# A change to a kernel

A Trainium2 kernel in Tile for eight cores. Each change is traced through the code before it is run; then its result is given, and at the end why.

## The inputs

From the reference program:

~~~python
kernel_name = 'mk_adaln_d1_jaxref_r8_9a4510'
~~~

The reference program's inputs, by name, type and shape, before any split over the cores:

~~~text
L0_attn_x: bfloat16 [8, 512, 128]
L0_attn_norm_w: bfloat16 [128]
L0_attn_Wq: bfloat16 [64, 128]
L0_attn_Wk: bfloat16 [64, 128]
L0_attn_Wv: bfloat16 [64, 128]
L0_attn_wi_w: bfloat16 [1, 128]
L0_attn_wi_b: bfloat16 [1]
L0_attn_wf_w: bfloat16 [1, 128]
L0_attn_wf_b: bfloat16 [1]
L0_attn_Wo: bfloat16 [64, 128]
L0_attn_bo: bfloat16 [64]
L0_attn_Wout: bfloat16 [128, 64]
L0_ffn_Wr: bfloat16 [128, 8]
L0_ffn_br: bfloat16 [8]
L0_ffn_W1: bfloat16 [8, 128, 256]
L0_ffn_b1: bfloat16 [8, 256]
L0_ffn_W2: bfloat16 [8, 256, 128]
L0_ffn_b2: bfloat16 [8, 128]
L0_c: bfloat16 [8, 128]
L0_wmod: bfloat16 [128, 768]
~~~

## The kernel

This version passes the check below.

~~~python
from concourse import mybir
from concourse.libnrt import logical_to_physical_core_id, PhysicalAddress, get_dma_mask_from_physical
BF = mybir.dt.bfloat16
F32 = mybir.dt.float32
ET = mybir.EngineType
AF = mybir.ActivationFunctionType
OP = mybir.AluOpType
KAPPA = 0.25
def input_shard_spec():
    a = ("core_a", "core_b", "hbm")
    return {"L0_attn_x": (a, None, None), "L0_c": (a, None)}
ORDER = (
    38, 3, 26, 31, 37, 4, 0, 5, 1022, 6, 1024, 39, 1025, 1023, 7, 27, 28, 40, 8, 1035, 1001, 50, 57, 82, 9, 41, 84, 83, 42, 85, 10, 93, 86, 43, 91,
    87, 61, 11, 44, 94, 88, -13, 48, 90, 51, 53, 46, 55, 1089, 58, 1033, 12, 45, 1062, 92, 34, -3, 49, 36, 54, 95, 47, 32, 56, 59, 30, 52, 100, 63,
    13, 60, 29, 96, -1, 101, 69, 1078, 14, 97, 70, 1002, 1098, 2099, -1, 65, 102, 15, 1079, -5, 123, 16, 66, -1, 124, 103, 1081, 71, 104, 105, 107,
    106, 80, 17, -1, 156, 72, 67, 125, 108, 109, 18, 68, 64, 73, 110, 1157, -8, 127, 19, 161, 126, 1074, 130, 129, 75, 128, 1162, 111, 20, -2, 205,
    158, 131, 132, 76, 206, 1160, 159, -2, 166, 113, 21, 133, 172, 112, 167, 209, 218, 168, 173, 121, 134, 115, 219, 114, 116, 117, 163, 170, 1210,
    169, 164, 171, 135, 1165, 120, 118, 119, 175, 136, 222, 176, 174, 138, 122, 142, 139, 140, 208, 144, 145, 141, 1077, -2, 150, 207, 177, -1, 151,
    137, 148, 1223, 211, 180, 220, 143, 146, 181, 212, 147, 152, -1, 185, 178, 213, 179, 186, 214, 1182, -8, 202, -1, 203, 1329, 187, 231, 188, 215,
    216, 1319, 1189, 234, -3, 193, 183, 232, 217, 194, 235, 184, 190, 195, 233, 149, 1334, 270, 191, 221, 204, 236, 271, 1326, 224, 153, 192, 323,
    -1, 154, 237, 1273, 199, 225, 200, 155, 1333, 238, 226, 239, 196, 201, 1321, 240, 197, 241, 1320, 272, 274, 275, 242, 1327, 243, 198, 244, 1277,
    245, 282, 247, 246, 279, 1276, 1330, 248, 283, -22, 278, 249, 1332, 227, 280, -4, 284, 250, 1318, -1, 228, 229, 252, 281, 1331, 253, 230, -3,
    254, 1328, -1, 255, 285, 1322, 256, -4, 286, 287, 1325, -2, 335, 288, 257, 258, 336, 289, 1324, 343, 259, 260, 344, 290, 337, 351, 261, 291, 352,
    292, 262, 345, -3, 367, 263, 368, 264, 295, 353, -2, 375, 1265, 376, 296, 293, 267, 369, 268, 266, 383, 294, 384, 1269, 297, 377, 370, 1346, 399,
    359, 400, 360, 354, 298, 374, 385, 373, 372, 300, 371, 355, 356, 301, 357, 361, 358, 302, 1338, 378, 349, 350, 347, 303, 386, 391, 392, 304, 382,
    381, 390, 1393, 387, 389, 1362, 305, 306, 435, 339, 403, 380, 307, 419, 308, 427, 420, 309, 398, 436, 310, 421, 340, 411, 311, 365, 312, 363,
    412, 348, 437, 1313, 404, 314, 428, 315, 316, 405, 341, 342, 379, 1317, 396, 364, 388, 395, 413, 397, 366, 451, 438, 1406, 443, 468, 429, 467,
    401, 452, 459, 402, 460, 453, 441, 439, 422, 444, 440, 1414, 442, 430, 407, 461, 408, 424, 426, 423, 454, 410, 425, 445, 434, 433, 462, 431, 432,
    456, 409, 455, 458, 457, 446, 466, 416, 418, 463, 415, 417, 465, 447, 449, 450, 448, 464, 469, 470,
)
class _Rec:
    def __init__(self, ops, *engines):
        self._ops, self._engines = ops, engines
    def __getattr__(self, meth):
        def call(*a, **kw):
            kw.pop("link", None)
            self._ops.append([lambda e=e: getattr(e, meth)(*a, **kw) for e in self._engines])
            return len(self._ops) - 1
        return call
def kernel(tc, ins, outs):
    nc = tc.nc
    I = {k.replace("L0_attn_", "").replace("L0_ffn_", "").replace("L0_", ""): v[:] for k, v in ins.items()}
    out = outs[0]
    with tc.sbuf_pool(name="sb", bufs=1) as sb, tc.psum_pool(name="ps", bufs=1) as ps:
        def t_(name, shape, dt=BF):
            return sb.tile(shape, dt, name=name)
        B = [ps.tile([128, 512], F32, name=f"bk{i}") for i in range(8)]
        ops = []
        V, S, G, T, SP = (_Rec(ops, r) for r in (nc.vector, nc.scalar, nc.gpsimd, nc.tensor, nc.sync))
        VG = _Rec(ops, nc.vector, nc.gpsimd)
        engines = {"V": nc.vector, "S": nc.scalar, "G": nc.gpsimd}
        def pair(*alts):
            ops.append([lambda x=x: getattr(engines[x[0]], x[1])(**x[2]) for x in alts])
            return len(ops) - 1
        def copy(out, in_):
            return pair(("S", "copy", dict(out=out, in_=in_)), ("V", "tensor_copy", dict(out=out, in_=in_)))
        def mul(out, in_, k):
            return pair(("S", "mul", dict(out=out, in_=in_, mul=k)), ("V", "tensor_scalar", dict(out=out, in0=in_, scalar1=k, scalar2=None, op0=OP.mult)))
        def bank(i, lo, shape, dt=F32):
            n = 1
            for s in shape[1:]:
                n *= s
            b = B[i][:]
            if dt == BF:
                b = b.bitcast(BF)
                lo = 2 * lo
            v = b[0:shape[0], lo:lo + n]
            if len(shape) == 3:
                v = v.rearrange("p (a b) -> p a b", a=shape[1])
            return v
        nc.scalar.preload_act_table_set("natural_log_exp_and_others")
        xs = t_("xs", [128, 2, 2, 128])
        cin = t_("cin", [128, 1])
        wmod = t_("wmod", [128, 768])
        wq = t_("wq", [64, 128]); wk = t_("wk", [64, 128])
        wvo = t_("wvo", [128, 128])
        wout = t_("wout", [128, 64])
        nw = t_("nw", [128, 1]); wif = t_("wif", [128, 2])
        bor = t_("bor", [128, 64]); bfr = t_("bfr", [128, 1])
        wr = t_("wr", [128, 8]); br1 = t_("br1", [128, 8]); b1r = t_("b1r", [128, 2048])
        w1 = t_("w1", [128, 8, 256]); w2 = t_("w2", [128, 16, 128])
        b2r = t_("b2r", [128, 128])
        VG.memset(b2r[:], 0.0)
        VG.memset(b1r[:], 0.0)
        VG.memset(br1[:], 0.0)
        SP.dma_start(out=xs[:].rearrange("p h c m -> p h (c m)"), in_=I["x"][0].rearrange("(h p c) m -> p h (c m)", h=2, c=2))
        SP.dma_start(out=cin[:], in_=I["c"].rearrange("o m -> m o"), allow_slow_non_contiguous=True)
        SP.dma_start(out=wmod[:], in_=I["wmod"])
        SP.dma_start(out=nw[:], in_=I["norm_w"].unsqueeze(1), allow_slow_non_contiguous=True)
        SP.dma_start(out=wif[:, 0:1], in_=I["wi_w"].rearrange("o m -> m o"), allow_slow_non_contiguous=True)
        SP.dma_start(out=wif[:, 1:2], in_=I["wf_w"].rearrange("o m -> m o"), allow_slow_non_contiguous=True)
        SP.dma_start(out=wq[:], in_=I["Wq"])
        SP.dma_start(out=wk[:], in_=I["Wk"])
        SP.dma_start(out=wvo[0:64, :], in_=I["Wv"])
        SP.dma_start(out=wvo[64:128, :], in_=I["Wo"])
        SP.dma_start(out=bfr[:], in_=I["wf_b"].partition_broadcast(128))
        SP.dma_start(out=w1[:], in_=I["W1"].rearrange("e m f -> m e f"))
        SP.dma_start(out=bor[:], in_=I["bo"].partition_broadcast(128))
        SP.dma_start(out=wout[:], in_=I["Wout"])
        SP.dma_start(out=b1r[0:1, :], in_=I["b1"].rearrange("(o e) f -> o (e f)", o=1))
        SP.dma_start(out=w2[:], in_=I["W2"].rearrange("e (i k) h -> (e i) k h", i=16))
        SP.dma_start(out=wr[:], in_=I["Wr"])
        SP.dma_start(out=br1[0:1, :], in_=I["br"].unsqueeze(0))
        SP.dma_start(out=b2r[0:128:16, :], in_=I["b2"])
        dm = t_("dm", [128, 256])
        VG.memset(dm[:], 0.0)
        onesb = t_("onesb", [128, 128])
        VG.memset(onesb[:], 1.0)
        ident32 = t_("ident32", [128, 128], F32)
        ones32 = t_("ones32", [128, 128], F32)
        VG.memset(ones32[:], 1.0)
        epsl = t_("epsl", [128, 1], F32); VG.memset(epsl[:], 1e-5)
        epsr = t_("epsr", [128, 1], F32); VG.memset(epsr[:], 1e-6)
        G.affine_select(out=ident32[:], in_=ones32[:], pattern=[[1, 128]], compare_op=OP.is_equal, fill=0.0, base=0, channel_multiplier=-1)
        ident = t_("ident", [128, 128])
        G.affine_select(out=ident[:], in_=onesb[:], pattern=[[1, 128]], compare_op=OP.is_equal, fill=0.0, base=0, channel_multiplier=-1)
        strict = t_("strict", [128, 128])
        G.affine_select(out=strict[:], in_=onesb[:], pattern=[[1, 128]], compare_op=OP.is_gt, fill=0.0, base=0, channel_multiplier=-1)
        incl = t_("incl", [128, 128])
        G.affine_select(out=incl[:], in_=onesb[:], pattern=[[1, 128]], compare_op=OP.is_ge, fill=0.0, base=0, channel_multiplier=-1)
        negbig = t_("negbig", [128, 256], F32)
        VG.memset(negbig[:], -3.0e38)
        tt1 = t_("tt1", [128, 4], F32)
        G.iota(out=tt1[:].rearrange("p (h c) -> p h c", h=2), pattern=[[256, 2], [1, 2]], base=1, channel_multiplier=2, allow_small_or_imprecise_dtypes=True)
        k1 = t_("k1", [128, 128])
        VG.memset(k1[:], 0.0)
        VG.memset(k1[0:1, :], 1.0 / (128.0 * KAPPA))
        woX = t_("woX", [65, 129])
        VG.memset(woX[:], 0.0)
        VG.memset(woX[64:65, 128:129], 1.0)
        oT = [t_(f"oT{h}", [65, 256]) for h in range(2)]
        ob = t_("ob", [128, 4, 128])
        VG.memset(ob[:], 1.0)
        wog = t_("wog", [128, 128])
        VG.memset(wog[:, 64:128], 0.0)
        small = B[0]
        modc_ps = small[:, 0:6]
        wrr_ps = small[:, 64:72]
        zr_ps = [bank(2 + h, 256, [128, 2, 2]) for h in range(2)]
        F_ps = [bank(2 + h, 264, [128, 2]) for h in range(2)]
        ss_ps = [bank(2 + h, 272, [128, 2]) for h in range(2)]
        yv = [B[1][:, 0:256].rearrange("p (a b) -> p a b", a=2), B[0][:, 256:512].rearrange("p (a b) -> p a b", a=2)]
        MM = dict(skip_group_check=True)
        for b in (0, 1):
            T.matmul(B[b][:], dm[:, 0:128], dm[:].unsqueeze(1).to_broadcast([128, 2, 256]), start=True, stop=True, **MM)
        ce = t_("ce", [128, 1], F32); cr = t_("cr", [128, 1], F32)
        sl = t_("sl", [128, 2])
        S.activation(ce[:], cin[:], AF.Exp, scale=-1.0)
        V.tensor_scalar(out=ce[:], in0=ce[:], scalar1=1.0, scalar2=None, op0=OP.add)
        V.reciprocal(out=cr[:], in_=ce[:])
        V.tensor_scalar(out=sl[:, 0:1], in0=cin[:], scalar1=cr[:], scalar2=None, op0=OP.mult)
        V.scalar_tensor_tensor(out=sl[:, 1:2], in0=cin[:], scalar=cr[:], in1=sl[:, 0:1], op0=OP.mult, op1=OP.subtract)
        for i in range(6):
            for hl in range(2):
                T.matmul(modc_ps[:, i:i + 1], wmod[:, i * 128:(i + 1) * 128], sl[:, hl:hl + 1], start=False, stop=False, **MM)
            if i in (1, 4):
                T.matmul(modc_ps[:, i:i + 1], ident[:], onesb[:, 0:1], start=False, stop=True, **MM)
        modc = t_("modc", [128, 6], F32)
        V.tensor_copy(modc[:], modc_ps)
        sa_c, ca1_c, sb_c, cb1_c = modc[:, 0:1], modc[:, 1:2], modc[:, 3:4], modc[:, 4:5]
        nwf = t_("nwf", [128, 1], F32)
        VG.tensor_copy(nwf[:], nw[:])
        wz = t_("wz", [128, 2, 2])
        VG.tensor_scalar(out=wz[:, 0], in0=wif[:], scalar1=nwf[:], scalar2=None, op0=OP.mult)
        V.scalar_tensor_tensor(out=wz[:, 1], in0=wif[:], scalar=nwf[:], in1=wz[:, 0], op0=OP.mult, op1=OP.subtract)
        bfT = t_("bfT", [128, 4], F32)
        G.tensor_tensor(out=bfT[:], in0=tt1[:], in1=bfr[:].to_broadcast([128, 4]), op=OP.mult)
        gt_ps = bank(4, 0, [128, 128])
        T.matmul(gt_ps, wq[:], wk[:], start=True, stop=True, **MM)
        gt = t_("gt", [128, 128])
        V.tensor_scalar(out=gt[:], in0=gt_ps, scalar1=nwf[:], scalar2=1.0 / 64.0, op0=OP.mult, op1=OP.mult)
        wvo_ps = bank(5, 0, [128, 128], BF)
        T.transpose(wvo_ps, wvo[:], ident[:])
        wvoT = t_("wvoT", [128, 128])
        mul(wvoT[:], wvo_ps, nwf[:])
        gcol = t_("gcol", [128, 2], F32); sg = t_("sg", [128, 2], F32)
        gab = t_("gab", [128, 2], F32)
        VG.tensor_scalar(out=sg[:], in0=modc[:, 2:6:3], scalar1=0.0, scalar2=2.0, op0=OP.is_ge, op1=OP.mult)
        VG.tensor_scalar(out=sg[:], in0=sg[:], scalar1=-1.0, scalar2=None, op0=OP.add)
        VG.tensor_tensor(out=gab[:], in0=modc[:, 2:6:3], in1=sg[:], op=OP.mult)
        VG.tensor_scalar(out=gab[:], in0=gab[:], scalar1=0.25, scalar2=None, op0=OP.max)
        VG.tensor_tensor(out=gcol[:], in0=gab[:], in1=sg[:], op=OP.mult)
        dga = t_("dga", [128, 128])
        VG.tensor_scalar(out=dga[:], in0=ident[:], scalar1=gcol[:, 0:1], scalar2=None, op0=OP.mult)
        gb_r = t_("gb_r", [128, 128], F32)
        gbp = bank(6, 0, [128, 128])
        T.transpose(gbp, gcol[:, 1:2].to_broadcast([128, 128]), ident32[:])
        copy(gb_r[:], gbp)
        VG.tensor_scalar(out=wog[:, 0:64], in0=wout[:], scalar1=gcol[:, 0:1], scalar2=None, op0=OP.mult)
        vcol = t_("vcol", [128, 1], F32); vb = t_("vb", [128, 1])
        VG.tensor_scalar(out=vcol[:], in0=cb1_c, scalar1=-1.0 / 128.0, scalar2=None, op0=OP.mult)
        VG.tensor_scalar(out=vcol[:], in0=sb_c, scalar1=1.0 / (128.0 * KAPPA), scalar2=vcol[:], op0=OP.mult, op1=OP.add)
        VG.tensor_copy(vb[:], vcol[:])
        amat = t_("amat", [128, 128])
        VG.tensor_scalar(out=amat[:], in0=ident[:], scalar1=cb1_c, scalar2=vcol[:], op0=OP.mult, op1=OP.add)
        w1p = t_("w1p", [128, 2048])
        w1f = w1[:].rearrange("p e f -> p (e f)")
        def fold(n):
            wp = bank((6, 7, 6, 7)[n], 0, [128, 512])
            T.matmul(wp, amat[:], w1f[:, 512 * n:512 * n + 512], start=True, stop=False, **MM)
            T.matmul(wp, k1[:], b1r[:, 512 * n:512 * n + 512], start=False, stop=True, **MM)
            copy(w1p[:, 512 * n:512 * n + 512], wp)
        wrp = t_("wrp", [128, 8])
        def fold_router():
            T.matmul(wrr_ps, vb[:].to_broadcast([128, 128]), wr[:], start=False, stop=False, **MM)
            T.matmul(wrr_ps, k1[:], br1[:], start=False, stop=True, **MM)
            V.scalar_tensor_tensor(out=wrp[:], in0=wr[:], scalar=cb1_c, in1=wrr_ps, op0=OP.mult, op1=OP.add)
        hT = t_("hT", [128, 4, 128])
        u = t_("u", [128, 512])
        vE = t_("vE", [128, 4, 65]); vEA = t_("vEA", [128, 2, 65])
        r_ = t_("r_", [128, 4], F32); rho = t_("rho", [128, 4], F32); r2 = t_("r2", [128, 4], F32); nr = t_("nr", [128, 4], F32)
        lnm = t_("lnm", [128, 4], F32)
        a_ = t_("a_", [128, 4], F32); q_ = t_("q_", [128, 4], F32)
        z_ = t_("z_", [128, 4, 2], F32)
        zh = t_("zh", [128, 2, 4])
        M = [t_(f"M{h}", [128, 256], F32) for h in range(2)]
        r0 = t_("r0", [128, 4, 128], F32)
        x1 = [t_(f"x1{h}", [128, 2, 128], F32) for h in range(2)]
        Sm = [t_(f"Sm{h}", [128, 2, 256]) for h in range(2)]
        mine = [t_(f"mine{h}", [128, 2, 128]) for h in range(2)]
        gat = [t_(f"gat{h}", [128, 7, 2, 128]) for h in range(2)]
        def norm(h, src, nm):
            st = t_(f"st{nm}{h}", [128, 2, 6], F32); mv = t_(f"mv{nm}{h}", [128, 2, 2], F32)
            for c in range(2):
                V.bn_stats(out=st[:, c], in_=src[:, c])
                V.bn_aggr(out=mv[:, c], in_=st[:, c])
            ln = t_(f"ln{nm}{h}", [128, 2], F32); rs = t_(f"rs{nm}{h}", [128, 2], F32)
            S.activation(ln[:], mv[:, :, 1], AF.Ln, bias=epsl[:])
            S.activation(rs[:], ln[:], AF.Exp, scale=-0.5)
            xn = t_(f"xn{nm}{h}", [128, 2, 128], F32)
            nmr = t_(f"nmr{nm}{h}", [128, 2], F32)
            V.scalar_tensor_tensor(out=nmr[:], in0=mv[:, :, 0], scalar=-1.0, in1=rs[:], op0=OP.mult, op1=OP.mult)
            for c in range(2):
                a, b = rs[:, c:c + 1], nmr[:, c:c + 1]
                pair(("V", "tensor_scalar", dict(out=xn[:, c], in0=src[:, c], scalar1=mv[:, c, 0:1], scalar2=a, op0=OP.subtract, op1=OP.mult)),
                              ("S", "activation", dict(out=xn[:, c], in_=src[:, c], func=AF.Identity, scale=a, bias=b)),
                              ("G", "tensor_scalar", dict(out=xn[:, c], in0=src[:, c], scalar1=a, scalar2=b, op0=OP.mult, op1=OP.add)))
            return xn
        def hTh(h):
            return hT[:, 2 * h:2 * h + 2].rearrange("p a b -> p (a b)")
        xns = [norm(h, xs[:, h], "a") for h in range(2)]
        for h in range(2):
            J = slice(2 * h, 2 * h + 2)
            xT = bank(2 + h, 0, [128, 256])
            for c in range(2):
                T.transpose(xT[:, c * 128:(c + 1) * 128], xns[h][:, c], ident32[:])
            pair(("V", "tensor_scalar", dict(out=hTh(h), in0=xT, scalar1=ca1_c, scalar2=sa_c, op0=OP.mult, op1=OP.add)),
                 ("S", "activation", dict(out=hTh(h), in_=xT, func=AF.Identity, scale=ca1_c, bias=sa_c)))
            hsq = t_(f"hsq{h}", [128, 2, 128])
            hq = hsq[:].rearrange("p a b -> p (a b)")
            pair(("S", "activation", dict(out=hq, in_=hTh(h), func=AF.Square)), ("V", "tensor_tensor", dict(out=hq, in0=hTh(h), in1=hTh(h), op=OP.mult)))
            for c in range(2):
                j = 2 * h + c
                for hl in range(2):
                    T.matmul(zr_ps[h][:, c], hT[:, j], wz[:, hl], start=(c == 0 and hl == 0), stop=(hl == 1), **MM)
            for c in range(2):
                T.matmul(ss_ps[h][:, c:c + 1], hsq[:, c], onesb[:, 0:1], start=(c == 0), stop=True, **MM)
            S.activation(lnm[:, J], ss_ps[h], AF.Ln, bias=epsr[:], scale=1.0 / 128.0)
            S.activation(r_[:, J], lnm[:, J], AF.Exp, scale=-0.5)
            rb = r_[:, J].unsqueeze(2)
            V.tensor_tensor(out=zh[:, 0, J], in0=zr_ps[h][:, :, 1], in1=r_[:, J], op=OP.mult)
            V.tensor_tensor(out=z_[:, J], in0=zr_ps[h], in1=rb.to_broadcast([128, 2, 2]), op=OP.mult)
            V.tensor_tensor(out=zh[:, 1, J], in0=z_[:, J, 1], in1=zh[:, 0, J], op=OP.subtract)
            for hl in range(2):
                zf = lambda j, n: zh[:, hl, j:j + 1].to_broadcast([128, n])
                T.matmul(F_ps[h], incl[:], zf(2 * h, 2), start=(hl == 0), stop=False, **MM)
                if h:
                    for c in range(2):
                        T.matmul(F_ps[h], onesb[:], zf(c, 2), start=False, stop=False, **MM)
                T.matmul(F_ps[h][:, 1:2], incl[:], zf(2 * h + 1, 1), start=False, stop=False, **MM)
                T.matmul(F_ps[h][:, 0:1], strict[:], zf(2 * h + 1, 1), start=False, stop=(hl == 1), **MM)
            VG.tensor_tensor(out=q_[:, J], in0=z_[:, J, 0], in1=bfT[:, J], op=OP.subtract)
            V.tensor_tensor(out=a_[:, J], in0=q_[:, J], in1=F_ps[h], op=OP.subtract)
        for h in range(2):
            abc = bank(2 + h, 0, [128, 256])
            for c in range(2):
                T.transpose(abc.rearrange("p (q c) -> p c q", c=2)[:, c], a_[:, 2 * h + c:2 * h + c + 1].to_broadcast([128, 128]), ident32[:])
            V.tensor_tensor_scan(M[h][:], abc, negbig[:], -3.0e38 if h == 0 else M[0][:, 255:256], OP.max, OP.max)
        for h in range(2):
            J = slice(2 * h, 2 * h + 2)
            u_ps = bank(4 + h, 0, [128, 256])
            T.matmul(u_ps, gt[:], hTh(h), start=True, stop=True, **MM)
            mul(u[:, 256 * h:256 * h + 256], u_ps, nwf[:])
            S.activation(r2[:, J], lnm[:, J], AF.Exp, scale=-1.0)
            S.activation(rho[:, J], lnm[:, J], AF.Exp, scale=0.5)
            VG.tensor_scalar(out=nr[:, J], in0=r_[:, J], scalar1=-1.0, scalar2=None, op0=OP.mult)
        r0p = bank(7, 0, [128, 4, 128])
        for j in range(4):
            T.matmul(r0p[:, j], hT[:, j], dga[:], start=(j == 0), stop=False, **MM)
            T.matmul(r0p[:, j], ident[:], xs[:, j // 2, j % 2], start=False, stop=True, **MM)
        copy(r0[:].rearrange("p a b -> p (a b)"), r0p.rearrange("p a b -> p (a b)"))
        for h in range(2):
            s_ps = bank(6 + h, 0, [128, 2, 256])
            for c in range(2):
                T.matmul(s_ps[:, c], hT[:, 2 * h + c], u[:, 256 * h:256 * h + 256], start=True, stop=True, **MM)
            copy(Sm[h][:].rearrange("p a b -> p (a b)"), s_ps.rearrange("p a b -> p (a b)"))
            for c in range(2):
                v = Sm[h][:, c].rearrange("p (c q) -> p c q", c=2)
                G.affine_select(out=v, in_=v, pattern=[[1, 2], [2, 128]], compare_op=OP.is_ge, fill=0.0, base=-c, channel_multiplier=-2)
        wo_ps = bank(6, 0, [128, 128], BF)
        T.transpose(wo_ps, wog[:], ident[:])
        copy(woX[0:64, 0:128], wo_ps[0:64])
        hk = t_("hk", [128, 2, 128])
        hk_ps = bank(6, 0, [128, 2, 128])
        for j in range(2):
            T.matmul(hk_ps[:, j], hT[:, j], ident[:], start=True, stop=True, **MM)
        copy(hk[:], hk_ps)
        for n in range(4):
            fold(n)
        fold_router()
        ot = t_("ot", [128, 4, 64], F32)
        for h in range(2):
            J = slice(2 * h, 2 * h + 2)
            vo = bank(4 + h, 0, [128, 2, 128])
            for c in range(2):
                T.matmul(vo[:, c], hT[:, 2 * h + c], wvoT[:], start=True, stop=True, **MM)
            for c in range(2):
                j = 2 * h + c
                V.scalar_tensor_tensor(out=ot[:, j], in0=vo[:, c, 64:128], scalar=nr[:, j:j + 1], in1=bor[:], op0=OP.mult, op1=OP.subtract)
            V.tensor_tensor(out=vE[:, J, 0:64], in0=vo[:, :, 0:64], in1=r2[:, J].unsqueeze(2).to_broadcast([128, 2, 64]), op=OP.mult)
            VG.tensor_copy(vE[:, J, 64], r_[:, J])
            VG.tensor_scalar(out=ot[:, J], in0=ot[:, J], scalar1=40.0, scalar2=None, op0=OP.min)
            S.activation(ot[:, J], ot[:, J], AF.Exp)
            S.activation(ot[:, J], ot[:, J], AF.Ln, bias=1.0)
            S.activation(ob[:, J, 0:64], ot[:, J], AF.Exp, scale=-1.0)
            oT_ps = bank(4 + h, 256, [128, 256], BF)
            for c in range(2):
                T.transpose(oT_ps[:, c * 128:(c + 1) * 128], ob[:, 2 * h + c], ident[:])
            copy(oT[h][:], oT_ps[0:65])
        cA = M[0][:, 255:256]
        ncA = t_("ncA", [128, 1], F32); eA = t_("eA", [128, 2], F32); EB = t_("EB", [128, 2, 128]); uEB = t_("uEB", [128, 256]); sta = t_("sta", [128, 65])
        h2 = [t_(f"h2{h}", [128, 256]) for h in range(2)]
        Gs = [t_(f"Gs{h}", [128, 256]) for h in range(2)]
        gs = [t_(f"gs{h}", [128, 2], F32) for h in range(2)]
        def core(h):
            J = slice(2 * h, 2 * h + 2)
            Mv = M[h][:].rearrange("p (q c) -> p c q", c=2)
            D = t_(f"D{h}", [128, 2, 2, 128])
            Pm = t_(f"P{h}", [128, 2, 256])
            if h:
                VG.tensor_scalar(out=ncA[:], in0=cA, scalar1=-1.0, scalar2=None, op0=OP.mult)
                S.activation(eA[:], a_[:, 0:2], AF.Exp, bias=ncA[:])
                S.activation(EB[:], Mv, AF.Exp, bias=cA, scale=-1.0)
                VG.tensor_tensor(out=vEA[:], in0=vE[:, 0:2], in1=eA[:].unsqueeze(2).to_broadcast([128, 2, 65]), op=OP.mult)
                st_ps = bank(3, 256, [128, 65])
                for j in range(2):
                    T.matmul(st_ps, hk[:, j], vEA[:, j], start=(j == 0), stop=(j == 1), **MM)
                copy(sta[:], st_ps)
                VG.tensor_tensor(out=uEB[:], in0=u[:, 256:512], in1=EB[:].rearrange("p a b -> p (a b)"), op=OP.mult)
            num = bank(2 + h, 0, [65, 256])
            if h:
                T.matmul(num, sta[:], uEB[:], start=True, stop=False, **MM)
            for c in range(2):
                S.activation(D[:, c], Mv, AF.Exp, bias=a_[:, 2 * h + c:2 * h + c + 1], scale=-1.0)
                V.scalar_tensor_tensor(out=Pm[:, c], in0=D[:, c].rearrange("p b c -> p (b c)"), scalar=1.0, in1=Sm[h][:, c], op0=OP.min, op1=OP.mult)
                T.matmul(num, vE[:, 2 * h + c], Pm[:, c], start=(c == 0 and h == 0), stop=(c == 1), **MM)
            hn = t_(f"hn{h}", [65, 256])
            V.tensor_tensor(out=hn[:], in0=num, in1=oT[h][:], op=OP.mult)
            at = bank(4 + h, 0, [128, 2, 129])
            dn = t_(f"dn{h}", [128, 2], F32)
            for c in range(2):
                T.matmul(at[:, c], hn[:, c * 128:(c + 1) * 128], woX[:], start=True, stop=True, **MM)
            V.scalar_tensor_tensor(out=dn[:], in0=at[:, :, 128], scalar=-1.0, in1=rho[:, J], op0=OP.mult, op1=OP.max)
            V.tensor_tensor(out=dn[:], in0=at[:, :, 128], in1=dn[:], op=OP.max)
            V.reciprocal(out=dn[:], in_=dn[:])
            for c in range(2):
                V.scalar_tensor_tensor(out=x1[h][:, c], in0=at[:, c, 0:128], scalar=dn[:, c:c + 1], in1=r0[:, 2 * h + c], op0=OP.mult, op1=OP.add)
            xn2 = norm(h, x1[h], "b")
            h2p = bank(2 + h, 0, [128, 256])
            for c in range(2):
                T.transpose(h2p[:, c * 128:(c + 1) * 128], xn2[:, c], ident32[:])
            pair(("S", "activation", dict(out=h2[h][:], in_=h2p, func=AF.Copy, bias=KAPPA)),
                 ("V", "tensor_scalar", dict(out=h2[h][:], in0=h2p, scalar1=KAPPA, scalar2=None, op0=OP.add)))
            lg_ps = bank(4 + h, 300, [128, 2, 8])
            for c in range(2):
                T.matmul(lg_ps[:, c], h2[h][:, c * 128:(c + 1) * 128], wrp[:], start=True, stop=True, **MM)
            m8 = t_(f"m8{h}", [128, 2, 8], F32); ge = t_(f"ge{h}", [128, 2, 8], F32)
            for c in range(2):
                V.max(out=m8[:, c], in_=lg_ps[:, c])
            V.tensor_tensor(out=ge[:], in0=lg_ps, in1=m8[:, :, 0:1].to_broadcast([128, 2, 8]), op=OP.subtract)
            S.activation(ge[:], ge[:], AF.Exp)
            g8 = t_(f"g8{h}", [128, 2, 8]); g = t_(f"g{h}", [128, 2, 128])
            for c in range(2):
                V.scalar_tensor_tensor(out=g8[:, c], in0=lg_ps[:, c], scalar=m8[:, c, 1:2], in1=ge[:, c], op0=OP.is_ge, op1=OP.mult, accum_out=gs[h][:, c:c + 1])
            copy(g[:].rearrange("p c (e i) -> p (c e) i", e=8), g8[:].rearrange("p c e -> p (c e)").unsqueeze(2).to_broadcast([128, 16, 16]))
            V.reciprocal(out=gs[h][:], in_=gs[h][:])
            Gp = bank(4 + h, 0, [128, 256], BF)
            for c in range(2):
                T.transpose(Gp[:, c * 128:(c + 1) * 128], g[:, c], ident[:])
            copy(Gs[h][:], Gp)
        for h in range(2):
            core(h)
        w2g = t_("w2g", [128, 16, 128])
        for k in range(16):
            VG.tensor_tensor(out=w2g[:, k], in0=w2[:, k], in1=gb_r[:], op=OP.mult)
        b2e = t_("b2e", [128, 128])
        VG.tensor_tensor(out=b2e[:], in0=b2r[:], in1=gb_r[:], op=OP.mult)
        w1k = w1p[:].rearrange("p (a k) -> p k a", k=16)
        zbanks = ((6, 7, 2, 4, 6, 7, 2, 4), (6, 7, 2, 4, 3, 5, 6, 7))
        for h in range(2):
            Gb = Gs[h][:].unsqueeze(1).to_broadcast([128, 2, 256])
            for n in range(8):
                z2 = bank(zbanks[h][n], 0, [128, 2, 256])
                fk = t_(f"fk{h}_{n}", [128, 2, 256])
                for d in range(2):
                    T.matmul(z2[:, d], w1k[:, 2 * n + d], h2[h][:], start=True, stop=True, **MM)
                rk = t_(f"rk{h}_{n}", [128, 2, 256])
                i = pair(("S", "activation", dict(out=rk[:].rearrange("p a b -> p (a b)"), in_=z2.rearrange("p a b -> p (a b)"), func=AF.Relu)),
                         ("V", "scalar_tensor_tensor", dict(out=fk[:], in0=z2, scalar=0.0, in1=Gb, op0=OP.max, op1=OP.mult)))
                VG.tensor_tensor(out=fk[:], in0=rk[:], in1=Gb, op=OP.mult, link=i)
                for d in range(2):
                    for c in range(2):
                        T.matmul(yv[h][:, c], fk[:, d, c * 128:(c + 1) * 128], w2g[:, 2 * n + d], start=False, stop=False, **MM)
            for c in range(2):
                T.matmul(yv[h][:, c], Gs[h][:, c * 128:(c + 1) * 128], b2e[:], start=False, stop=True, **MM)
            for c in range(2):
                V.scalar_tensor_tensor(out=mine[h][:, c], in0=yv[h][:, c], scalar=gs[h][:, c:c + 1], in1=x1[h][:, c], op0=OP.mult, op1=OP.add)
        with tc.manual_schedule():
            for i in ORDER:
                if i >= 0:
                    ops[i % 1000][i // 1000]()
                for _ in range(-i):
                    nc.tensor.matmul(B[1][:, 256:384], dm[:, 0:128], dm[:, 0:128], start=False, stop=True, skip_group_check=True)
        ov = out.rearrange("b (h p c) m -> h p b c m", h=2, c=2)
        with tc.collective(replica_groups=[list(range(8))], shared_outs=[t[:] for t in gat], sems=2) as cc:
            for arm in tc.SwitchCoreId([ET.Pool, ET.SP], n=128):
                rank = arm.logical % 8
                base = arm.logical - rank
                phys = [logical_to_physical_core_id(base + r, arm.node_id_4) for r in range(8)]
                masks = [get_dma_mask_from_physical(phys[r], phys[0]) for r in range(8)]
                root = PhysicalAddress.from_phys(phys[0], node_id=arm.node_id_4)
                if rank:
                    for h in range(2):
                        cc.remote_dma(gat[h][:, rank - 1], mine[h][:], remote_sem=cc.sems[h], pid=root.pnc, routing_id=root.rid, dma_engine_mask=masks[rank])
                else:
                    cc.wait_entry_barrier(synchronizes=[t[:] for t in gat])
                    for h in range(2):
                        cc.wait_inc(cc.sems[h], sum(m.bit_count() for m in masks[1:]), acquire=[gat[h][:]])
                        nc.sync.dma_start(out=ov[h][:, 1:8], in_=gat[h][:])
        for h in range(2):
            nc.scalar.dma_start(out=ov[h][:, 0], in_=mine[h][:])
~~~

## The check

Each version is built for the chip and then run in the instruction-level simulator with its race detector on. The run must end, and the outputs must be finite and agree with the reference within bounds. A version can fail by a data race, a semaphore race, a deadlock, NaN or inf, wrong values, a read of memory that it has not written, or a refusal by the build. The simulator fills memory that was never written with NaN and refuses most reads of bytes that still belong to an earlier tile. Tile gives a tile its slot at its first write; tiles of one tag take their slots in the order in which the code first writes them, while other ready work may be reordered; a deadlock over slots is found when the kernel is built. The race detector takes semaphore waits and drains, with what follows from them, as order. Queue order serves between TensorE's matmuls and transposes, except in the row-tile case below; on another engine it does not order a compute instruction's write after an earlier compute instruction's read, whatever the distance. It also counts as data races, when nothing orders them, two engines on one PSUM bank and 32-partition quadrant, reads included; two matmuls from different row tiles of one tiling mode into one bank and quadrant; and two Pool instructions in which different Q7 cores both read or both write the same 16 partitions, the cores being counted from each operand's start partition. A wait on an engine's compute instruction covers its earlier compute instructions. Most reads of SBUF or PSUM bytes last written under another tensor's name are refused, padding included.

## Change 1, to the kernel above

~~~diff
--- before.py
+++ after.py
@@ -2,6 +2,7 @@
 from concourse.libnrt import logical_to_physical_core_id, PhysicalAddress, get_dma_mask_from_physical
 BF = mybir.dt.bfloat16
 F32 = mybir.dt.float32
+FH = mybir.dt.float16
 ET = mybir.EngineType
 AF = mybir.ActivationFunctionType
 OP = mybir.AluOpType
@@ -10,23 +11,23 @@
     a = ("core_a", "core_b", "hbm")
     return {"L0_attn_x": (a, None, None), "L0_c": (a, None)}
 ORDER = (
-    38, 3, 26, 31, 37, 4, 0, 5, 1022, 6, 1024, 39, 1025, 1023, 7, 27, 28, 40, 8, 1035, 1001, 50, 57, 82, 9, 41, 84, 83, 42, 85, 10, 93, 86, 43, 91,
-    87, 61, 11, 44, 94, 88, -13, 48, 90, 51, 53, 46, 55, 1089, 58, 1033, 12, 45, 1062, 92, 34, -3, 49, 36, 54, 95, 47, 32, 56, 59, 30, 52, 100, 63,
-    13, 60, 29, 96, -1, 101, 69, 1078, 14, 97, 70, 1002, 1098, 2099, -1, 65, 102, 15, 1079, -5, 123, 16, 66, -1, 124, 103, 1081, 71, 104, 105, 107,
-    106, 80, 17, -1, 156, 72, 67, 125, 108, 109, 18, 68, 64, 73, 110, 1157, -8, 127, 19, 161, 126, 1074, 130, 129, 75, 128, 1162, 111, 20, -2, 205,
-    158, 131, 132, 76, 206, 1160, 159, -2, 166, 113, 21, 133, 172, 112, 167, 209, 218, 168, 173, 121, 134, 115, 219, 114, 116, 117, 163, 170, 1210,
-    169, 164, 171, 135, 1165, 120, 118, 119, 175, 136, 222, 176, 174, 138, 122, 142, 139, 140, 208, 144, 145, 141, 1077, -2, 150, 207, 177, -1, 151,
-    137, 148, 1223, 211, 180, 220, 143, 146, 181, 212, 147, 152, -1, 185, 178, 213, 179, 186, 214, 1182, -8, 202, -1, 203, 1329, 187, 231, 188, 215,
-    216, 1319, 1189, 234, -3, 193, 183, 232, 217, 194, 235, 184, 190, 195, 233, 149, 1334, 270, 191, 221, 204, 236, 271, 1326, 224, 153, 192, 323,
-    -1, 154, 237, 1273, 199, 225, 200, 155, 1333, 238, 226, 239, 196, 201, 1321, 240, 197, 241, 1320, 272, 274, 275, 242, 1327, 243, 198, 244, 1277,
-    245, 282, 247, 246, 279, 1276, 1330, 248, 283, -22, 278, 249, 1332, 227, 280, -4, 284, 250, 1318, -1, 228, 229, 252, 281, 1331, 253, 230, -3,
-    254, 1328, -1, 255, 285, 1322, 256, -4, 286, 287, 1325, -2, 335, 288, 257, 258, 336, 289, 1324, 343, 259, 260, 344, 290, 337, 351, 261, 291, 352,
-    292, 262, 345, -3, 367, 263, 368, 264, 295, 353, -2, 375, 1265, 376, 296, 293, 267, 369, 268, 266, 383, 294, 384, 1269, 297, 377, 370, 1346, 399,
-    359, 400, 360, 354, 298, 374, 385, 373, 372, 300, 371, 355, 356, 301, 357, 361, 358, 302, 1338, 378, 349, 350, 347, 303, 386, 391, 392, 304, 382,
-    381, 390, 1393, 387, 389, 1362, 305, 306, 435, 339, 403, 380, 307, 419, 308, 427, 420, 309, 398, 436, 310, 421, 340, 411, 311, 365, 312, 363,
-    412, 348, 437, 1313, 404, 314, 428, 315, 316, 405, 341, 342, 379, 1317, 396, 364, 388, 395, 413, 397, 366, 451, 438, 1406, 443, 468, 429, 467,
-    401, 452, 459, 402, 460, 453, 441, 439, 422, 444, 440, 1414, 442, 430, 407, 461, 408, 424, 426, 423, 454, 410, 425, 445, 434, 433, 462, 431, 432,
-    456, 409, 455, 458, 457, 446, 466, 416, 418, 463, 415, 417, 465, 447, 449, 450, 448, 464, 469, 470,
+    24, 3, 23, 39, 34, 1, 4, 5, 1022, 6, 27, 41, 35, 32, 1025, 28, 7, 38, 1029, 40, 8, 1036, 2, 0, 31, 51, 85, 58, 9, 42, 30, 83, 1026, 33, 86, 1037,
+    94, 10, 84, 43, 95, 87, 92, 62, 11, 44, 88, 93, 45, 96, 90, 1063, -14, 54, 12, 49, 52, 91, 59, 47, 97, 56, 101, 46, 99, -1, 102, 53, 13, 60, 55,
+    100, 57, 48, 50, 124, 64, 14, 125, 61, -2, 66, 70, 1103, 79, 15, 71, 1080, 67, 1126, 1072, 16, -6, 105, 82, 106, 108, 107, -1, 157, 73, 81, 104,
+    17, 1074, 1158, -4, 68, 128, 130, 129, 131, 127, 18, 1075, -2, 76, 1069, 109, 110, -3, 132, 19, 133, 111, 1077, -2, 194, 65, 195, 134, 162, 112,
+    20, 167, 159, 168, 135, 114, 163, 113, 198, 21, 1122, -4, 116, 117, 118, 115, 169, 161, 1199, 136, -4, 121, 137, 119, 172, 166, 120, 139, 138,
+    1149, 142, 143, 140, 141, 146, 145, 173, 160, 123, 164, 147, 144, 148, 170, 207, 165, -1, 151, 197, 174, -1, 152, 196, 1078, 150, 208, 200, -2,
+    154, 153, 171, 201, 177, 182, 175, 178, 183, 202, 211, 176, 155, 225, 209, 191, 220, 223, 1184, 1264, 179, 228, 1329, 192, 222, 221, 180, 203,
+    226, 1328, 188, 224, 229, 1330, 204, 181, 205, 227, 156, 189, 1326, 206, 230, 185, 265, 1335, 231, 190, 186, 1267, 275, 193, 276, 212, 232, 187,
+    210, 233, 277, 1332, 278, 268, 270, 234, 271, 269, 213, 279, 1324, 235, 236, 272, 1323, 238, 266, 237, 1321, 284, 241, 239, 1274, 281, 242, 273,
+    240, 214, 285, 1327, 243, -30, 280, 282, 215, 286, 1322, 244, 216, 245, 283, 246, 1325, 1247, 217, 218, 1320, 248, 219, -1, 249, 1334, 250, 287,
+    1336, -5, 251, 252, 288, 1331, 253, 289, 254, 345, 255, 1333, 346, 290, 256, 291, 337, 258, 347, 338, 257, 292, 353, 260, 294, 354, 259, 377,
+    293, 378, 339, 261, 297, 262, 295, 263, 298, 369, 296, 370, 361, 299, 1355, 1340, 362, 402, 401, 300, 363, 301, 1371, 358, 357, 360, 1302, 385,
+    393, 2303, 386, 342, 1379, 341, 343, 304, 387, 374, 1348, 376, 344, 305, 373, 359, 375, 364, 394, 306, 384, 381, 382, 383, 395, 307, 365, 308,
+    368, 437, 309, 1388, 310, 405, 351, 311, 349, 429, 406, 312, 366, 430, 313, 407, 367, 314, 352, 350, 421, 1315, 413, 1396, 316, 391, 431, 390,
+    453, 317, 318, 392, 438, 319, 389, 454, 422, 439, 414, 408, 1432, 397, 470, 400, 398, 415, 1455, 399, 469, 410, 409, 411, 445, 423, 446, 403,
+    461, 459, 1416, 462, 440, 447, 435, 433, 434, 436, 424, 460, 444, 443, 463, 441, 404, 442, 457, 426, 428, 448, 425, 458, 427, 420, 419, 464, 417,
+    418, 452, 451, 449, 450, 468, 467, 465, 466, 412, 471, 472,
 )
 class _Rec:
     def __init__(self, ops, *engines):
@@ -61,8 +62,8 @@
             for s in shape[1:]:
                 n *= s
             b = B[i][:]
-            if dt == BF:
-                b = b.bitcast(BF)
+            if dt != F32:
+                b = b.bitcast(dt)
                 lo = 2 * lo
             v = b[0:shape[0], lo:lo + n]
             if len(shape) == 3:
@@ -114,6 +115,8 @@
         G.affine_select(out=ident32[:], in_=ones32[:], pattern=[[1, 128]], compare_op=OP.is_equal, fill=0.0, base=0, channel_multiplier=-1)
         ident = t_("ident", [128, 128])
         G.affine_select(out=ident[:], in_=onesb[:], pattern=[[1, 128]], compare_op=OP.is_equal, fill=0.0, base=0, channel_multiplier=-1)
+        identh = t_("identh", [128, 128], FH)
+        VG.tensor_copy(identh[:], ident32[:])
         strict = t_("strict", [128, 128])
         G.affine_select(out=strict[:], in_=onesb[:], pattern=[[1, 128]], compare_op=OP.is_gt, fill=0.0, base=0, channel_multiplier=-1)
         incl = t_("incl", [128, 128])
@@ -214,7 +217,6 @@
         z_ = t_("z_", [128, 4, 2], F32)
         zh = t_("zh", [128, 2, 4])
         M = [t_(f"M{h}", [128, 256], F32) for h in range(2)]
-        r0 = t_("r0", [128, 4, 128], F32)
         x1 = [t_(f"x1{h}", [128, 2, 128], F32) for h in range(2)]
         Sm = [t_(f"Sm{h}", [128, 2, 256]) for h in range(2)]
         mine = [t_(f"mine{h}", [128, 2, 128]) for h in range(2)]
@@ -227,7 +229,7 @@
             ln = t_(f"ln{nm}{h}", [128, 2], F32); rs = t_(f"rs{nm}{h}", [128, 2], F32)
             S.activation(ln[:], mv[:, :, 1], AF.Ln, bias=epsl[:])
             S.activation(rs[:], ln[:], AF.Exp, scale=-0.5)
-            xn = t_(f"xn{nm}{h}", [128, 2, 128], F32)
+            xn = t_(f"xn{nm}{h}", [128, 2, 128], FH)
             nmr = t_(f"nmr{nm}{h}", [128, 2], F32)
             V.scalar_tensor_tensor(out=nmr[:], in0=mv[:, :, 0], scalar=-1.0, in1=rs[:], op0=OP.mult, op1=OP.mult)
             for c in range(2):
@@ -241,9 +243,9 @@
         xns = [norm(h, xs[:, h], "a") for h in range(2)]
         for h in range(2):
             J = slice(2 * h, 2 * h + 2)
-            xT = bank(2 + h, 0, [128, 256])
-            for c in range(2):
-                T.transpose(xT[:, c * 128:(c + 1) * 128], xns[h][:, c], ident32[:])
+            xT = bank(2 + h, 0, [128, 256], FH)
+            for c in range(2):
+                T.transpose(xT[:, c * 128:(c + 1) * 128], xns[h][:, c], identh[:])
             pair(("V", "tensor_scalar", dict(out=hTh(h), in0=xT, scalar1=ca1_c, scalar2=sa_c, op0=OP.mult, op1=OP.add)),
                  ("S", "activation", dict(out=hTh(h), in_=xT, func=AF.Identity, scale=ca1_c, bias=sa_c)))
             hsq = t_(f"hsq{h}", [128, 2, 128])
@@ -284,11 +286,6 @@
             S.activation(r2[:, J], lnm[:, J], AF.Exp, scale=-1.0)
             S.activation(rho[:, J], lnm[:, J], AF.Exp, scale=0.5)
             VG.tensor_scalar(out=nr[:, J], in0=r_[:, J], scalar1=-1.0, scalar2=None, op0=OP.mult)
-        r0p = bank(7, 0, [128, 4, 128])
-        for j in range(4):
-            T.matmul(r0p[:, j], hT[:, j], dga[:], start=(j == 0), stop=False, **MM)
-            T.matmul(r0p[:, j], ident[:], xs[:, j // 2, j % 2], start=False, stop=True, **MM)
-        copy(r0[:].rearrange("p a b -> p (a b)"), r0p.rearrange("p a b -> p (a b)"))
         for h in range(2):
             s_ps = bank(6 + h, 0, [128, 2, 256])
             for c in range(2):
@@ -300,11 +297,6 @@
         wo_ps = bank(6, 0, [128, 128], BF)
         T.transpose(wo_ps, wog[:], ident[:])
         copy(woX[0:64, 0:128], wo_ps[0:64])
-        hk = t_("hk", [128, 2, 128])
-        hk_ps = bank(6, 0, [128, 2, 128])
-        for j in range(2):
-            T.matmul(hk_ps[:, j], hT[:, j], ident[:], start=True, stop=True, **MM)
-        copy(hk[:], hk_ps)
         for n in range(4):
             fold(n)
         fold_router()
@@ -328,7 +320,7 @@
                 T.transpose(oT_ps[:, c * 128:(c + 1) * 128], ob[:, 2 * h + c], ident[:])
             copy(oT[h][:], oT_ps[0:65])
         cA = M[0][:, 255:256]
-        ncA = t_("ncA", [128, 1], F32); eA = t_("eA", [128, 2], F32); EB = t_("EB", [128, 2, 128]); uEB = t_("uEB", [128, 256]); sta = t_("sta", [128, 65])
+        ncA = t_("ncA", [128, 1], F32); eA = t_("eA", [128, 2], F32); EB = t_("EB", [128, 2, 128]); uEB = t_("uEB", [128, 256]); sta = t_("sta", [128, 65]); stc = t_("stc", [128, 65], F32)
         h2 = [t_(f"h2{h}", [128, 256]) for h in range(2)]
         Gs = [t_(f"Gs{h}", [128, 256]) for h in range(2)]
         gs = [t_(f"gs{h}", [128, 2], F32) for h in range(2)]
@@ -342,11 +334,20 @@
                 S.activation(eA[:], a_[:, 0:2], AF.Exp, bias=ncA[:])
                 S.activation(EB[:], Mv, AF.Exp, bias=cA, scale=-1.0)
                 VG.tensor_tensor(out=vEA[:], in0=vE[:, 0:2], in1=eA[:].unsqueeze(2).to_broadcast([128, 2, 65]), op=OP.mult)
-                st_ps = bank(3, 256, [128, 65])
+                st_ps, cs_ps = B[0][:, 80:145], B[0][:, 160:225]
                 for j in range(2):
-                    T.matmul(st_ps, hk[:, j], vEA[:, j], start=(j == 0), stop=(j == 1), **MM)
-                copy(sta[:], st_ps)
+                    T.matmul(cs_ps, onesb[:], vEA[:, j], start=False, stop=(j == 1), **MM)
+                for j in range(2):
+                    T.matmul(st_ps, xns[0][:, j], vEA[:, j], start=False, stop=(j == 1), **MM)
+                mul(stc[:], cs_ps, sa_c)
+                V.scalar_tensor_tensor(out=sta[:], in0=st_ps, scalar=ca1_c, in1=stc[:], op0=OP.mult, op1=OP.add)
                 VG.tensor_tensor(out=uEB[:], in0=u[:, 256:512], in1=EB[:].rearrange("p a b -> p (a b)"), op=OP.mult)
+            r0p = bank(2 + h, 256, [128, 2, 128])
+            r0 = t_(f"r0{h}", [128, 2, 128], F32)
+            for c in range(2):
+                T.matmul(r0p[:, c], hT[:, 2 * h + c], dga[:], start=(c == 0), stop=False, **MM)
+                T.matmul(r0p[:, c], ident[:], xs[:, h, c], start=False, stop=True, **MM)
+            copy(r0[:], r0p)
             num = bank(2 + h, 0, [65, 256])
             if h:
                 T.matmul(num, sta[:], uEB[:], start=True, stop=False, **MM)
@@ -364,11 +365,11 @@
             V.tensor_tensor(out=dn[:], in0=at[:, :, 128], in1=dn[:], op=OP.max)
             V.reciprocal(out=dn[:], in_=dn[:])
             for c in range(2):
-                V.scalar_tensor_tensor(out=x1[h][:, c], in0=at[:, c, 0:128], scalar=dn[:, c:c + 1], in1=r0[:, 2 * h + c], op0=OP.mult, op1=OP.add)
+                V.scalar_tensor_tensor(out=x1[h][:, c], in0=at[:, c, 0:128], scalar=dn[:, c:c + 1], in1=r0[:, c], op0=OP.mult, op1=OP.add)
             xn2 = norm(h, x1[h], "b")
-            h2p = bank(2 + h, 0, [128, 256])
-            for c in range(2):
-                T.transpose(h2p[:, c * 128:(c + 1) * 128], xn2[:, c], ident32[:])
+            h2p = bank(2 + h, 0, [128, 256], FH)
+            for c in range(2):
+                T.transpose(h2p[:, c * 128:(c + 1) * 128], xn2[:, c], identh[:])
             pair(("S", "activation", dict(out=h2[h][:], in_=h2p, func=AF.Copy, bias=KAPPA)),
                  ("V", "tensor_scalar", dict(out=h2[h][:], in0=h2p, scalar1=KAPPA, scalar2=None, op0=OP.add)))
             lg_ps = bank(4 + h, 300, [128, 2, 8])
~~~

### Trace

1. Hunks in order.
- `FH = mybir.dt.float16` is added and `ORDER` is replaced.
- `bank()` bitcasts for any `dt != F32`.
- `identh` is a new [128,128] fp16 tile copied from `ident32`.
- The single `r0` tile goes.
- `xn` becomes fp16. `xT` and `h2p` become fp16 views of banks 2 and 3, transposed with `identh`.
- The `r0p` block on bank 7 and the `hk` block on bank 6 go.
- `stc` is added. `core(1)` forms `cs_ps` and `st_ps` in B[0] columns 160:225 and 80:145, then `stc` and `sta`.
- `r0p` moves into `core`, to bank 2+h columns 256:512, with a tile `r0{h}`.
- The x1 line reads `r0[:, c]`.

2. Numbering. Removed: 9 `r0p` ops and 3 `hk` ops. Added: 1 `identh`, 2 `cs` matmuls, 1 extra vector op, and 5 `r0p` ops for each of two halves. The net is +2, so the highest index goes from 470 to 472, which `ORDER` ends on. Anchors:
- `identh` 29, zeroing matmuls 40 and 41, `modc` copy 61, first norm 83-91, second 92-100.
- `xT` 101/102 and 124/125. Scans 153 and 156. `s_ps` 167/168 and 172/173. Folds 179-190, router 191-193.
- core(0) 220-263, core(1) 264-319, `w2g` 320-335, `b2e` 336.
- FFN trip n starts at 337+8n, then at 405+8n.

3. Start of `ORDER`. Each memset precedes its DMA (1 before 17, 2 before 20, 0 before 21). `ones32` 24 precedes `ident32` 27, which precedes 1029 (`identh` on Pool). `onesb` 23 precedes 28. All of 47-60 precede 61. Ops 89 and 98 (`nmr` of the first norms) are never issued. Is an unwritten `nmr` read? 90, 91, 99 and 100 use alternative 0, which reads `mv` and `rs` but not `nmr`. No.

4. fp16 transposes. `T.transpose(xT[...], xns[h][:, c], identh[:])` has fp16 data, identity and output. The Trainium skill's PSUM page says a transpose writes its input dtype uncast, in pairs of 2-byte slots. Here the runs are 128 elements, step 1, starting at bytes 0 and 256, so every pair is an aligned word. 101 follows 1029 and 90, 102 follows 91, and 124/125 follow 99/100. Readers 1103 and 1126 read fp16 PSUM at element alignment, which is legal. The full 256 elements are written before the read.

5. Such a transpose also clears its bank's written bits. Does it hit an open group? 101/102 come before the first `zr_ps` matmul 105. 248/249 in bank 2 come after `num` is read by 231 and `r0p` by 224. 304/305 in bank 3 come after 287 and 279. No group is open.

6. `zr`, `ss` and `F` in banks 2 and 3. 105, 106, 108, 107 precede 109 (start). 116 (start) follows readers 111, 113 and 114. In bank 3, 128 leads 130, 129, 131. 132 follows them, and 139 follows 134, 136 and 137. Each later start lands on a finished group.

7. `r0p` in bank 2. Does a start from `num` split the group? The order is 220 (start), 223, 222, 221. 223 finds clear bits and overwrites; 222 adds; 221 adds to 220. Copy 224 follows, then `num` starts at 227 and 230 adds. The earlier contents at 256:512 were read by 123, and `abc` by 153, both before 220. The split does not occur.

8. Bank 3: 275 (start), 276, 277, 278, copy 279, and only then 280 (start of `num`), 286, 283. 156 and 150 precede 275. The order of 286 and 283 does not matter, because both add to 280. Closed.

9. `cs_ps` and `st_ps` use `start=False`. What do they add to? Op 40 zeroes all 512 columns of B[0] with `start=True`, and leaves the bits set. Every other B[0] matmul (`modc` 0:6, `wrr` 64:72, `yv[1]` 256:512) uses `start=False`. Columns 80:145 and 160:225 overlap none of these. The sums therefore start at zero.

10. Algebra. Before, `hk` was h in token rows, so the state was hT·vEA. Now hT[f,t] = ca1[f]·xn[t,f] + sa[f]; the state is ca1·Σxn·v + sa·Σv. The all-ones stationary puts Σv on every partition. 272 multiplies by `sa_c`, 273 applies `ca1_c` and adds. Both are [128,1] columns. 267 precedes 268, 270, 271 and 269; these precede 272 and 273, then 280. The values agree; fp16 has more mantissa than bf16.

11. `T.matmul(st_ps, xns[0][:, j], vEA[:, j], ...)` mixes fp16 stationary with bf16 moving. Is that refused? The Trainium skill does not say, and no printed line shows a check on it. This stays open as a build risk.

12. Removed blocks. `hk` and the old `r0` have no remaining reader. Bank 6 now goes 167/168, 169, 177, 178, 179/180, 181, 185/186, 187, 337. Bank 7 goes 172/173, 174, 182/183, 1184, 188/189, 190, 345. Every evacuation precedes the next start.

13. core(0) tail: 250 reads `h2p`, then 251/252. 257 and 258 read the logits before `Gp` 261/262, and 263 before 361 in bank 4. 1247 (ScalarE) reads `nmr` 245, already issued. In core(1), 301 precedes 1302 and 2303, which use `nmr`.

14. FFN. Alternative 1 at 1355, 1371, 1379 and 1455 writes `fk` directly, and 356, 372, 380 and 456 are absent. Other trips issue both the `rk` and the `fk` op. Bank reuse: 369 follows 339, 377 follows 347, 385 follows 1355, 405 follows 1371, 437 follows 306, 445 follows 319, 453 follows 407, 461 follows 415. 412, the last y matmul, precedes 471 and 472.

15. Pool neighbours. 1036 is `woX` [0:65] on Pool and 1037 is `woX[64:65, 128:129]` on Pool; before, the second ran on VectorE. Counted from the operand start, partition 64 is core 4's in the first and core 0's in the second, so queue order alone would not do. The two overlap in bytes in the same tile, so a write-after-write edge is traced; Tile generates semaphores from such edges. Whether a same-engine edge of this kind ever loses its wait is not printed. A residual data-race risk remains. No other Pool operand starts off partition 0.

16. Names and space. `r00`, `r01`, `stc` and `identh` collide with no other name. SBUF use shrinks, since `xn` halves and `hk` goes.

17. Forecast: a pass. The riskiest new access is the `r0p` group sharing a bank with `num`; it is closed by 224 before 227 and 279 before 280. The residuals are the Pool pair 1036/1037 first, then the mixed-dtype matmul; neither is shown to fail.

Verdict before the run: it passes the check (chance of passing: 69 in 100).

### Result

The version passed the check.

## Why change 1 passed

A near version was refused by the build:

~~~text
AssertionError: scalar_tensor_tensor: in0 and in1 cannot both be in PSUM; an instruction reads at most one non-scalar input from PSUM (copy one to SBUF first)
~~~

From that version to this one (the hunks that bear on the fault; one other is left out):

~~~diff
--- before.py
+++ after.py
@@ -343,8 +343,10 @@
                 V.scalar_tensor_tensor(out=sta[:], in0=st_ps, scalar=ca1_c, in1=stc[:], op0=OP.mult, op1=OP.add)
                 VG.tensor_tensor(out=uEB[:], in0=u[:, 256:512], in1=EB[:].rearrange("p a b -> p (a b)"), op=OP.mult)
-            r0 = bank(2 + h, 256, [128, 2, 128])
-            for c in range(2):
-                T.matmul(r0[:, c], hT[:, 2 * h + c], dga[:], start=(c == 0), stop=False, **MM)
-                T.matmul(r0[:, c], ident[:], xs[:, h, c], start=False, stop=True, **MM)
+            r0p = bank(2 + h, 256, [128, 2, 128])
+            r0 = t_(f"r0{h}", [128, 2, 128], F32)
+            for c in range(2):
+                T.matmul(r0p[:, c], hT[:, 2 * h + c], dga[:], start=(c == 0), stop=False, **MM)
+                T.matmul(r0p[:, c], ident[:], xs[:, h, c], start=False, stop=True, **MM)
+            copy(r0[:], r0p)
             num = bank(2 + h, 0, [65, 256])
             if h:
~~~

The place most easily broken is the attention-gate residual, which moves from bank 7 into `bank(2 + h, 256, [128, 2, 128])`. Its consumer is `V.scalar_tensor_tensor(out=x1[h][:, c], in0=at[:, c, 0:128], scalar=dn[:, c:c + 1], in1=r0[:, c], ...)`, where `at` is already a PSUM tile. VectorE may take only one tensor input from PSUM, a rule stated by the build message and also by the Trainium skill's PSUM page. The line that keeps the rule is `copy(r0[:], r0p)` into the SBUF tile `r0 = t_(f"r0{h}", [128, 2, 128], F32)`, issued as 224 and 279.

The near version had `r0 = bank(2 + h, 256, ...)` and no copy, so `in0` and `in1` were both PSUM. The message names exactly that for `scalar_tensor_tensor`. On trn2 the skill says the second PSUM input reads as zeros with no error.

The copy also finishes with the residual before `num` opens its own group in the same bank: 224 precedes 227 and 279 precedes 280. In B[0], `cs_ps` and `st_ps` add onto columns zeroed by the opening `start=True` matmul and touched by no other sum.

The trace in hindsight. The forecast was right. Steps 7 and 8 gave the copy before `num`, but for accumulation order only; no step checked the one-PSUM-input rule on the x1 line, which the near version broke. Step 10 is sound, and `sta` there reads `st_ps` as its only PSUM tensor, `stc` being SBUF. The pass settles, for the build and the simulator, the doubts left open in step 11 (fp16 with bf16 operands) and step 15 (1036 with 1037). Step 15 rested on unprinted Tile dependency handling.

To carry over. When a matmul result is moved between PSUM and SBUF, check every VectorE consumer for a second tensor input in PSUM; here the evacuating copy is required by `at`, not optional.
